# A change to a kernel

A Trainium2 kernel in raw Bass. Each change is traced through the code before it is run; then its result is given, and at the end why.

## The inputs

The reference program's inputs, by name, type and shape:

~~~text
L0_attn_x: float32 [4, 1024, 256]
L0_attn_Wc_down: float32 [256, 128]
L0_attn_Wq_up: float32 [128, 256]
L0_attn_Wkv_up: float32 [128, 32]
L0_attn_Wc_proj: float32 [256, 256]
L0_ffn_centroids: float32 [8, 256]
L0_ffn_ln_g: float32 [8, 256]
L0_ffn_ln_b: float32 [8, 256]
L0_ffn_W1: float32 [8, 256, 1024]
L0_ffn_b1: float32 [8, 1024]
L0_ffn_W2: float32 [8, 1024, 256]
L0_ffn_b2: float32 [8, 256]
~~~

## The kernel

This version passes the check below. Parts that the changes do not touch are left out, as marked.

~~~python
from contextlib import ExitStack
import concourse.bass as bass
import concourse.mybir as mybir
F32 = mybir.dt.float32
BF16 = mybir.dt.bfloat16
I32 = mybir.dt.int32
U32 = mybir.dt.uint32
ALU = mybir.AluOpType
ACT = mybir.ActivationFunctionType
AX = mybir.AxisListType.X
ds = bass.ds
P = 128
B, T, D = 4, 1024, 256
NTOK = B * T
NT = NTOK // P
TB = T // P
NH, HD = 16, 16
LAT = D // 2
GH = 4
NG = NH // GH
NQ = 512
QC = T // NQ
DC = D // P
EPS = 1e-5
SCALE = 1.0 / HD ** 0.5
LOWEST = -3.0e38
E, F = 8, 1024
FC = F // P
NPAR = 2 * DC + FC
NS = NT + E - 1
QPART = (0, 0, 0, 1, 1, 2)
KPART = (0, 1, 2, 0, 1, 0)
NR = len(QPART) * HD
KR = NR + 3
NB = B * NG
LATE = E - 2
STEPS = [(c, j, max(0, j - c * (NQ // P)) * P) for c in range(QC) for j in range((c + 1) * (NQ // P))]
DIAG = [s for s, (c, j, off) in enumerate(STEPS) if j >= c * (NQ // P)]
LAST = len(STEPS) - 1
C0 = NQ // P - 1
UNITS = [[(h, h + 1) for h in range(0, GH, 2)] if NQ - off > NQ // 2 else [tuple(range(GH))] for _, _, off in STEPS]
UNIT_AT = [sum(len(u) for u in UNITS[:s]) for s in range(len(STEPS) + 1)]
NU = UNIT_AT[-1]
RB = 4
RING = 3
def unit_of(bank, s):
    w = NQ - STEPS[s][2]
    if w > NQ // 2:
        return bank[:, :, 0:w]
    return bank.rearrange("p u q -> p (u q)")[:, 0:GH * w].rearrange("p (h q) -> p h q", h=GH)
BW = NQ // P
MS = GH * BW
def max_units(c):
    rows = [(h, i) for h in range(GH) for i in range(c * BW, (c + 1) * BW)]
    whole = [(h, i, k, NQ, (k + 1) * BW == i + 1) for h, i in rows for k in range((i + 1) // BW)]
    rests = [(h, i, (i + 1) // BW, (i + 1) % BW * P, True) for h, i in rows if (i + 1) % BW]
    pairs = []
    while rests:
        one = rests.pop(0)
        mate = next(k for k, two in enumerate(rests) if two[3] == NQ - one[3])
        pairs.append([one, rests.pop(mate)])
    return [[m] for m in whole] + pairs
SETS = [max_units(c) for c in range(QC)]
MAXES = SETS[0] + SETS[1]
NM = len(MAXES)
SET_FIRST = [0, len(SETS[0])]
SET_LAST = [len(SETS[0]) - 1, NM - 1]
M_STEPS = 4
FIRST = ("k0", "k1", "q00", "q01", "q10", "q11")
PIECES = {"q00": (0, 2), "q01": (0, 6), "k0": (1, 2), "k1": (1, 5), "q10": (2, 2), "q11": (2, 6)}
ORDER = list(PIECES)
VALUES_AT = (1, 8)
KEYS_AT = (1, 9)
def piece_no(b, name):
    return b * len(FIRST) + (ORDER if b else FIRST).index(name)
LEAD = 38
EARLY = 22
MLAT = 5
def schedule():
    cols = [0.0]
    for n in range(NB):
        for s, (_, _, off) in enumerate(STEPS):
            for heads in UNITS[s]:
                cols.append(cols[-1] + len(heads) * (NQ - off) / NQ)
    c0 = cols[UNIT_AT[C0 + 1]]
    def reached(x):
        return EARLY + x * (c0 + LEAD - EARLY) / c0 if x < c0 else x + LEAD
    marks = []
    for r in range(NB):
        for n in range(NM):
            marks.append((NM * r + n, ("max", r, n)))
        for c in range(QC):
            marks.append((NM * r + SET_LAST[c] + MLAT + 0.5, ("m", r, c)))
    marks.append((SET_LAST[0] + 0.3, ("values", 0, None)))
    for b in range(1, B):
        for name, (g, s) in PIECES.items():
            marks.append((reached(cols[NU * (NG * (b - 1) + g) + UNIT_AT[s]]) + 0.2, ("piece", b, name)))
        g, s = VALUES_AT
        marks.append((reached(cols[NU * (NG * (b - 1) + g) + UNIT_AT[s]]) + 0.2, ("values", b, None)))
    marks.sort(key=lambda m: m[0])
    events = [e for _, e in marks]
    at = [sum(v < reached(x) for v, _ in marks) for x in cols]
    return events, at
EVENTS, EVENT_AT = schedule()
DONE = []
# ... lines 106 to 110 left out
DONE_AT = [DONE.index(event) + 1 for event in range(len(EVENTS))]
def beyond(t, start):
    return not isinstance(t, int) or t > start
def inside(t, end):
    return not isinstance(t, int) or t < end
def past(eng, sem, n):
    if beyond(n, 0):
        eng.wait_ge(sem, n)
def alone(eng, spare):
    eng.sem_inc(spare, 1)
def build(nc, x, Wc_down, Wq_up, Wkv_up, Wc_proj, centroids, ln_g, ln_b, W1, b1, W2, b2, out):
    nc.disable_value_cache = True
    with ExitStack() as ctx:
        sb = lambda name, shape, dt=F32: ctx.enter_context(nc.sbuf_tensor(name, shape, dt))
        sem = lambda name: ctx.enter_context(nc.semaphore(name))
        x1_rows = nc.dram_tensor("x1_rows", (NTOK, D), F32, kind="Internal").ap()
        W1s = sb("W1s", [P, DC, E * F])
        ident = sb("ident", [P, P])
        identb = sb("identb", [P, P], BF16)
        eps = sb("eps", [P, 1])
        IDX = sb("IDX", [P, NS], I32)
        EX = sb("EX", [P, NS], I32)
# ... lines 133 to 137 left out
        Y = sb("Y", [P, NT * D])
        attention(nc, eps, spare, x, Wc_down, Wq_up, Wkv_up, ident, identb, Y, W1s, w1_v, w1_in)
        with ExitStack() as fctx:
            W2s = fctx.enter_context(nc.sbuf_tensor("W2s", [P, E, FC * D], F32))
            PT = fctx.enter_context(nc.sbuf_tensor("PT", [P, NPAR, E], F32))
            route(nc, spare, x, Wc_proj, centroids, (ln_g, ln_b, b1), ident, eps, Y, W1s, w1_v, w1_in,
                  W2s, w2_v, w2_in, x1_rows, IDX, EX, PT)
            experts(nc, spare, b2, ident, eps, Y, W1s, w1_in, W2s, w2_in, x1_rows, IDX, EX, PT, out)
def attention(nc, eps, spare, x, Wc_down, Wq_up, Wkv_up, ident, identb, Y, W1s, w1_v, w1_in):
    with ExitStack() as ctx:
        sb = lambda name, shape, dt=F32: ctx.enter_context(nc.sbuf_tensor(name, shape, dt))
        sem = lambda name: ctx.enter_context(nc.semaphore(name))
        psum = lambda name, shape, dt=F32: ctx.enter_context(nc.psum_tensor(name, shape, dt))
        causal = sb("causal", [P, NQ])
        LT = sb("LT", [P, NTOK])
        Wq = sb("Wq", [P, D])
        WqT = sb("WqT", [P, NG, HD, GH])
        Wkv = sb("Wkv", [P, 2 * HD])
        Q = sb("Q", [P, NG, QC, GH, NQ], BF16)
        K = [sb(f"K{k}", [P, T], BF16) for k in range(2)]
        V = [sb(f"V{k}", [P, TB, HD, 2]) for k in range(2)]
        T1, T2, T3 = (sb(f"T{k}", [P, 2, T], BF16) for k in (1, 2, 3))
        K1, K2, K3 = (sb(f"KP{k}", [HD, T], BF16) for k in (1, 2, 3))
        R1 = sb("R1", [P, NQ])
        MP = [sb(f"MP{k}", [P, QC + 1, MS]) for k in range(2)]
        mx = sb("mx", [P, MS])
        mr = sb("mr", [P, 2, MS])
        NMX = [sb(f"NMX{c}", [P, 3, MS], BF16) for c in range(QC)]
        MT = [sb(f"MT{c}", [3 * MS, P], BF16) for c in range(QC)]
        junk = sb("junk", [P, 2, NQ], BF16)
        masks_made = sem("masks_made")
        w_in = sem("w_in")
        wq_turned = sem("wq_turned")
        ones_set = sem("ones_set")
        eps_set = sem("eps_set")
        with ExitStack() as c2:
            sb2 = lambda name, shape, dt=F32: c2.enter_context(nc.sbuf_tensor(name, shape, dt))
            ps2 = lambda name, shape, dt=F32: c2.enter_context(nc.psum_tensor(name, shape, dt))
            sem2 = lambda name: c2.enter_context(nc.semaphore(name))
            QT = 4
            W = QT * D
            X = Y
            XN = [sb2(f"XN{k}", [P, QT, D]) for k in range(2)]
            XT = [sb2(f"XT{k}", [P, DC, QT * P]) for k in range(2)]
# ... lines 182 to 201 left out
            def passes(eng, step):
                for t in range(N1):
                    step(t, t % 2)
            @block.sync
            def _(sp):
                for t in range(N1):
                    sp.dma_start(X[:, t * W:(t + 1) * W].rearrange("p (i d) -> p i d", d=D),
                                 xv[:, t * QT:(t + 1) * QT, :]).then_inc(x_in[t], 16)
                    if t == 1:
                        sp.dma_start(Wd[:, :, :], Wc_down.rearrange("(c p) n -> p c n", p=P)).then_inc(w_in, 16)
                        sp.dma_start(Wq[:, :], Wq_up[:, :]).then_inc(w_in, 16)
                        sp.dma_start(Wkv[:, :], Wkv_up[:, :]).then_inc(w_in, 16)
                for e in range(LATE):
                    sp.dma_start(W1s[:, :, e * F:(e + 1) * F], w1_v[e]).then_inc(w1_in, 16)
            @block.gpsimd
            def _(pool):
                pool.memset(ident[:, :], 0.0).then_inc(masks_made, 1)
                pool.memset(identb[:, :], 0.0).then_inc(masks_made, 1)
                pool.memset(causal[:, :], 0.0).then_inc(masks_made, 1)
                pool.wait_ge(masks_made, 3)
                for m in (ident, identb):
                    pool.affine_select(out=m[:, :], in_=m[:, :], compare_op=ALU.not_equal, fill=1.0, base=0,
                                       pattern=[[-1, P]], channel_multiplier=1).then_inc(masks_made, 1)
                m = causal[:, NQ - P:NQ]
                pool.affine_select(out=m, in_=m, compare_op=ALU.is_ge, fill=LOWEST, base=0,
                                   pattern=[[-1, P]], channel_multiplier=1).then_inc(masks_made, 1)
                for k in range(2):
                    pool.memset(K[k][:, :], 1.0).then_inc(ones_set, 1)
                    pool.memset(V[k][:, :, :, :], 1.0).then_inc(ones_set, 1)
                    pool.memset(MP[k][:, :, :], LOWEST).then_inc(ones_set, 1)
                pool.wait_ge(w_in, 48)
                pool.tensor_copy(WqT[:, :, :, :], Wq[:, :].rearrange("p (g h d) -> p g d h", g=NG, h=GH))\
                    .then_inc(wq_turned, 1)
# ... lines 235 to 237 left out
                def x_of(t, i):
                    return X[:, ds(t * W + i * D, D)]
                def statistics(t, k):
                    dve.wait_ge(x_in[t], 16)
                    alone(dve, spare)
                    for i in range(QT):
                        last = dve.bn_stats(st[k][:, i, :], x_of(t, i))
                    last.then_inc(stats, 1)
                    dve.wait_ge(stats, t + 1)
                    past(dve, xn_ready, QT * (t - 1))
                    alone(dve, spare)
                    for i in range(QT):
                        last = dve.bn_aggr(mv[k][:, i, :], st[k][:, i, :])
                    last.then_inc(aggr, 1)
                def inverse(t, k):
                    dve.wait_ge(sd_ready, t + 1)
                    dve.reciprocal(rs[k][:, :], sd[k][:, :]).then_inc(rstd, 1)
                def step(t, k):
                    more = inside(t, N1 - 1)
                    if more:
                        statistics(t + 1, 1 - k)
                    dve.wait_ge(rstd, t + 1)
                    past(dve, xt_ready, t)
                    for i in range(QT):
                        dve.tensor_scalar(XN[k][:, i, :], x_of(t, i), mv[k][:, i, 0:1], rs[k][:, i:i + 1],
                                          ALU.subtract, ALU.mult).then_inc(xn_ready, 1)
                    if more:
                        inverse(t + 1, 1 - k)
# ... lines 266 to 273 left out
                def down(t, k):
                    pe.wait_ge(xt_copied, DC * (t + 1))
                    pe.wait_ge(lt_copied, t + 1)
                    for c in range(DC):
                        mm = pe.matmul(ltp[k][:, :], Wd[:, c, :], XT[k][:, c, :], start=c == 0, stop=c == DC - 1)
                    mm.then_inc(lt_ready, 1)
                def step(t, k):
                    for i in range(QT):
                        pe.wait_ge(xn_ready, QT * t + i + 1)
                        for c in range(DC):
                            last = pe.transpose(xtp[k][:, c, i * P:(i + 1) * P], XN[k][:, i, c * P:(c + 1) * P],
                                                ident[:, :])
                    last.then_inc(xt_ready, 1)
                    if beyond(t, 0):
                        down(t - 1, 1 - k)
# ... lines 289 to 294 left out
                def root(t, k):
                    act.wait_ge(aggr, t + 1)
                    act.activation(sd[k][:, :], mv[k][:, :, 1], ACT.Sqrt, bias=eps[:, :]).then_inc(sd_ready, 1)
                def latent(t, k):
                    act.wait_ge(lt_ready, t + 1)
                    act.activation(LT[:, ds(t * (QT * P), QT * P)], ltp[k][:, :], ACT.Copy).then_inc(lt_copied, 1)
                def step(t, k):
                    if inside(t, N1 - 1):
                        root(t + 1, 1 - k)
                    act.wait_ge(xt_ready, t + 2)
                    for c in range(DC):
                        act.activation(XT[k][:, c, :], xtp[k][:, c, :], ACT.Copy).then_inc(xt_copied, 1)
                    if beyond(t, 0):
                        latent(t - 1, 1 - k)
# ... lines 309 to 311 left out
        PR = [sb(f"PR{k}", [P, GH, NQ]) for k in range(RB - 1)]
        late = [W1s[:, c, LATE * F:E * F].rearrange("p (h q) -> p h q", h=GH) for c in range(DC)]
        PR.append(late[0])
        OS, DEN = [late[1][:, c, :] for c in range(QC)], [late[1][:, QC + c, :] for c in range(QC)]
        RC = [sb(f"RC{c}", [P, 2 * GH * NQ // P]) for c in range(QC)]
        den_rows = nc.dram_tensor("den_rows", (QC, 2 * GH, NQ), F32, kind="Internal").ap()
        YT = Y[:, :].rearrange("p (c t) -> p c t", c=DC)
        ST = [psum(f"ST{k}", [P, 2, NQ]) for k in range(2)]
        ring = [psum(f"ring{k}", [P, NQ]) for k in range(RING)]
        OB = psum("OB", [P, NQ])
        first_ready = sem("first_ready")
        ring_ready = sem("ring_ready")
        ring_done = sem("ring_done")
# ... lines 325 to 345 left out
        def parts(name):
            c = int(name[-1])
            if name[0] == "k":
                return [t[:, c * NQ:(c + 1) * NQ] for t in (K1, K2, K3)]
            return [t[:, int(name[1]), c * NQ:(c + 1) * NQ] for t in (T1, T2, T3)]
        def rows_of(name):
            return HD if name[0] == "k" else P
        def first_room(name):
            i = FIRST.index(name)
            bank = ST[i // 2][:, i % 2, :] if i < 4 else ring[i - 4][:, :]
            return bank[0:rows_of(name), :], PR[i // GH][0:rows_of(name), i % GH, :]
        def parts_sent(eng, b, name):
            if name[0] == "k":
                eng.wait_ge(k_in, 16 * len(QPART) * b)
            else:
                for g in (2 * int(name[1]), 2 * int(name[1]) + 1):
                    eng.wait_ge(q_in[g], 16 * QC * len(QPART) * b)
        def wide(n, c):
            return n >= NB - 2 and c == QC - 1
        @block.tensor
        def _(pe):
            def weights(name):
                if name[0] == "k":
                    return Wkv[:, 0:HD]
                half = 2 * int(name[1])
                return WqT[:, half:half + 2, :, :].rearrange("p g d h -> p (g d h)")
            def piece(b, name, bank):
                c = int(name[-1])
                return pe.matmul(bank, weights(name), LT[:, b * T + c * NQ:b * T + (c + 1) * NQ], start=True, stop=True)
            def values(b, bank):
                for j in range(TB):
                    last = pe.matmul(bank[:, j * HD:(j + 1) * HD], LT[:, b * T + j * P:b * T + (j + 1) * P],
                                     Wkv[:, HD:2 * HD], start=True, stop=True)
                return last
            def neg_max(r, c, bank):
                pe.wait_ge(nmx_ready, QC * r + c + 1)
                return pe.transpose(bank[0:3 * MS, 0:P // 2].bitcast(BF16), NMX[c][:, :, :], identb[:, :])
            def maxes(r, n, bank):
                b, g = divmod(r, NG)
                if n == 0:
                    pe.wait_ge(k_in, 16 * len(QPART) * (b + 1))
                    pe.wait_ge(q_in[g], 16 * QC * len(QPART) * (b + 1))
                at = 0
                for h, i, k, w, _ in MAXES[n]:
                    last = pe.matmul(bank[:, at:at + w], Q[0:NR, g, i // BW, h, i % BW * P:(i % BW + 1) * P],
                                     K[b % 2][0:NR, k * NQ:k * NQ + w], start=True, stop=True)
                    at += w
                return last
            def event(k):
                kind, a, b = EVENTS[k]
                if k >= RING:
                    pe.wait_ge(ring_done, DONE_AT[k - RING])
                bank = ring[k % RING]
                if kind == "max":
                    last = maxes(a, b, bank)
                elif kind == "m":
                    last = neg_max(a, b, bank)
                elif kind == "values":
                    last = values(a, bank)
                else:
                    last = piece(a, b, bank[0:rows_of(b), :])
                last.then_inc(ring_ready, 1)
# ... lines 408 to 420 left out
            def pv(pair):
                for t in (2 * pair, 2 * pair + 1):
# ... lines 423 to 425 left out
                    if s in DIAG:
                        pe.wait_ge(masked, len(DIAG) * n + DIAG.index(s) + 1)
                    if j == 0:
                        pe.wait_ge(o_copied, QC * n + c)
                    if s == 0 and n % NG == 0:
                        pe.wait_ge(ring_done, DONE_AT[EVENTS.index(("values", n // NG, None))])
                    for h in range(GH):
                        last = pe.matmul(OB[32 * h:32 * h + 32, off:NQ], V[n // NG % 2][:, j, :, :].rearrange("p d u -> p (d u)"),
# ... lines 434 to 437 left out
            for name in FIRST:
                piece(0, name, first_room(name)[0]).then_inc(first_ready, 1)
            pe.wait_ge(resid, len(FIRST))
            for k in range(EVENT_AT[0]):
                event(k)
# ... lines 443 to 453 left out
        def _(act):
            def first(name):
                act.wait_ge(first_ready, FIRST.index(name) + 1)
                act.activation(parts(name)[0], first_room(name)[0], ACT.Copy).then_inc(part1, 1)
            def first2(name):
                act.wait_ge(resid, FIRST.index(name) + 1)
                act.activation(parts(name)[1], first_room(name)[1], ACT.Copy).then_inc(part2, 1)
            def second(b, name):
                act.wait_ge(ring_done, DONE_AT[EVENTS.index(("piece", b, name))])
                parts_sent(act, b, name)
                act.activation(parts(name)[1], R1[0:rows_of(name), :], ACT.Copy).then_inc(part2, 1)
            def out_copy(n, c):
                act.wait_ge(pv_done, (len(STEPS) * n + (LAST if c else C0)) // 2 + 1)
                past(act, o_out[c], 32 * n)
                act.activation(OS[c], OB[:, :], ACT.Copy).then_inc(o_copied, 1)
            first(FIRST[0])
            for name, last in zip(FIRST[1:], FIRST):
                first(name)
                first2(last)
            first2(FIRST[-1])
            act.wait_ge(part3, len(FIRST))
            for n in range(NB):
                b, g = divmod(n, NG)
                for s, (c, j, off) in enumerate(STEPS):
                    t = len(STEPS) * n + s
                    for u in range(UNIT_AT[s], UNIT_AT[s + 1]):
                        heads = UNITS[s][u - UNIT_AT[s]]
                        act.wait_ge(st_ready, NU * n + u + 1)
                        if u == UNIT_AT[s] and t >= RB:
                            act.wait_ge(pv_done, (t - RB) // 2 + 1)
                        act.activation(PR[t % RB][:, heads[0]:heads[-1] + 1, off:NQ], unit_of(ST[(NU * n + u) % 2], s),
                                       ACT.Exp, scale=SCALE).then_inc(exp_done, 1)
                    if s == 2 and n:
                        out_copy(n - 1, 1)
                    if s == C0 + 3:
                        out_copy(n, 0)
                    for name in PIECES:
                        if (g, s - 1) == PIECES[name] and b < B - 1:
                            second(b + 1, name)
            out_copy(NB - 1, 1)
        @block.vector
        def _(dve):
            def first(name):
                bank, left = first_room(name)
                dve.wait_ge(part1, FIRST.index(name) + 1)
                dve.tensor_tensor(left, bank, parts(name)[0], ALU.subtract).then_inc(resid, 1)
            def piece(k, b, name):
                parts_sent(dve, b, name)
                dve.tensor_copy(parts(name)[0], ring[k % RING][0:rows_of(name), :]).then_inc(part1, 1)
            def residual(k):
                _, b, name = EVENTS[k]
                dve.wait_ge(part1, piece_no(b, name) + 1)
                dve.wait_ge(part3, piece_no(b, name))
                rows = rows_of(name)
                dve.tensor_tensor(R1[0:rows, :], ring[k % RING][0:rows, :], parts(name)[0], ALU.subtract)\
                   .then_inc(ring_done, 1)
            def values(k, b):
                v = ring[k % RING][:, 0:TB * HD].rearrange("p (j d) -> p j d", j=TB)
                past(dve, pv_done, len(STEPS) * NG * (b - 1) // 2)
                dve.tensor_copy(V[b % 2][:, :, :, 0], v).then_inc(ring_done, 1)
            def max_rows(k, r, c):
                b, g = divmod(r, NG)
                if r:
                    dve.wait_ge(m_in[(r - 1) % NG][c], 16 * ((r - 1) // NG + 1))
                dve.tensor_copy(MT[c][:, :], ring[k % RING][0:3 * MS, 0:P // 2].bitcast(BF16)).then_inc(ring_done, 1)
            def take_max(k, r, n):
                done = DONE_AT[k]
                chunks = MAXES[n]
                if n in SET_FIRST and r >= 2:
                    dve.wait_ge(nmx_ready, QC * (r - 2) + SET_FIRST.index(n) + 1)
                if any(chunk[-1] for chunk in chunks):
                    past(dve, ring_done, done - 2)
                at = 0
                for h, i, key, w, diag in chunks:
                    c = i // BW
                    dst = MP[r % 2][:, c + key, h * BW + i % BW:h * BW + i % BW + 1]
                    src = ring[k % RING][:, at:at + w]
                    if diag:
                        op = dve.tensor_tensor_reduce(junk[:, done % 2, at:at + w], src, causal[:, NQ - w:NQ], 1.0, LOWEST,
                                                      ALU.add, ALU.max, dst)
                    else:
                        op = dve.tensor_reduce(dst, src, AX, ALU.max)
                    at += w
                op.then_inc(ring_done, 1)
            def merge(k, r):
                dve.wait_ge(ring_done, DONE_AT[k])
                past(dve, nmx_ready, QC * r)
                dve.tensor_tensor(mx[:, :], MP[r % 2][:, 1, :], MP[r % 2][:, 2, :], ALU.max).then_inc(merged, 1)
            def inverse(n, c):
                dve.wait_ge(o_out[c], 32 * (n + 1))
                den = DEN[c] if wide(n, c) else RC[c][:, :]
                dve.reciprocal(den, den).then_inc(inverted, 1)
            def events(lo, hi):
# ... lines 547 to 576 left out
        def _(pool):
            def third(b, name, left):
                pool.wait_ge(part2, piece_no(b, name) + 1)
                if b:
                    parts_sent(pool, b, name)
                _, p2, p3 = parts(name)
                pool.tensor_tensor(p3, left, p2, ALU.subtract).then_inc(part3, 1)
            def split_max(r, c):
                k = EVENTS.index(("max", r, SET_LAST[c]))
                pool.wait_ge(ring_done, DONE_AT[k])
                if r:
                    pool.wait_ge(ring_ready, EVENTS.index(("m", r - 1, c)) + 1)
# ... lines 589 to 593 left out
                def then(op):
                    step[0] += 1
                    op.then_inc(m_step, 1)
                    pool.wait_ge(m_step, base + step[0])
# ... lines 598 to 602 left out
                then(pool.tensor_tensor(mr[:, 1, :], mr[:, 0, :], n1, ALU.add))
                pool.tensor_scalar(n2, mr[:, 1, :], -1.0, None, ALU.mult).then_inc(nmx_ready, 1)
            def normalise(n, c):
                b, g = divmod(n, NG)
                if wide(n, c):
                    pool.wait_ge(inverted, n // 2 * QC + c + 1)
                else:
                    pool.wait_ge(den_in[c], 16 * (n // 2 + 1))
                y = YT[:, g // 2, b * T + c * NQ:b * T + (c + 1) * NQ]
                pool.tensor_tensor(y, y, DEN[c], ALU.mult).then_inc(normed, 1)
            def splits(lo, hi):
                for k in range(lo, hi):
                    kind, r, n = EVENTS[k]
                    if kind == "max" and n in SET_LAST:
                        split_max(r, SET_LAST.index(n))
# ... lines 618 to 620 left out
            for n in range(NB):
                b, g = divmod(n, NG)
                for s in range(len(STEPS)):
                    t = len(STEPS) * n + s
                    if s in DIAG:
# ... lines 626 to 629 left out
                        pool.affine_select(out=p, in_=p, compare_op=ALU.is_ge, fill=0.0, base=0,
                                           pattern=[[0, GH], [1, P]], channel_multiplier=-1).then_inc(masked, 1)
                    splits(EVENT_AT[NU * n + UNIT_AT[s]], EVENT_AT[NU * n + UNIT_AT[s + 1]])
                    for name in PIECES:
# ... lines 634 to 642 left out
        def _(sp):
            def made(b, name, part):
                sp.wait_ge((part1, part2, part3)[part], piece_no(b, name) + 1)
            def send_keys(b):
                for r, part in sorted(enumerate(KPART), key=lambda row: row[1]):
                    made(b, "k1", part)
                    sp.dma_start(K[b % 2][r * HD:(r + 1) * HD, :], (K1, K2, K3)[part][:, :]).then_inc(k_in, 16)
            def send_queries(b, g):
                half, quarter = divmod(g, 2)
                rows = slice(quarter * GH * HD, (quarter + 1) * GH * HD)
                for r, part in enumerate(QPART):
                    made(b, f"q{half}1", part)
                    for c in range(QC):
                        sp.dma_start(Q[r * HD:(r + 1) * HD, g, c, :, :].rearrange("d h q -> d (h q)"),
                                     (T1, T2, T3)[part][rows, half, c * NQ:(c + 1) * NQ]).then_inc(q_in[g], 16)
            def send_max(r, c):
                b, g = divmod(r, NG)
                sp.wait_ge(ring_done, DONE_AT[EVENTS.index(("m", r, c))])
                sp.dma_start(Q[NR:NR + 3, g, c, :, :].rearrange("a h q -> a (h q)"), MT[c][:, :]).then_inc(m_in[g][c], 16)
            def send_out(n, c):
                b, g = divmod(n, NG)
                sp.wait_ge(o_copied, QC * n + c + 1)
                rows = slice(g % 2 * GH * HD, (g % 2 + 1) * GH * HD)
                y = YT[rows, g // 2, b * T + c * NQ:b * T + (c + 1) * NQ]
                sp.dma_start(y, OS[c][0:P:2, :]).then_inc(o_out[c], 16)
                if wide(n, c):
                    sp.wait_ge(normed, (n // 2 - 1) * QC + c + 1)
                    sp.dma_start(DEN[c][rows, :], OS[c][1:P:2, :]).then_inc(o_out[c], 16)
                else:
                    past(sp, den_out[c], 16 * (n // 2))
                    sp.dma_start(RC[c][rows, :], OS[c][1:P:2 * HD, :]).then_inc(o_out[c], 16)
            def store_den(n, c):
                sp.wait_ge(inverted, n // 2 * QC + c + 1)
                past(sp, den_in[c], 16 * (n // 2))
                sp.dma_start(den_rows[c], RC[c][:, :]).then_inc(den_out[c], 16)
            def spread_den(n, c):
                sp.wait_ge(den_out[c], 16 * (n // 2 + 1))
                past(sp, normed, (n // 2 - 1) * QC + c + 1)
                sp.dma_start(DEN[c], den_rows[c].unsqueeze(1).broadcast_to([2 * GH, HD, NQ])).then_inc(den_in[c], 16)
            def sends(lo, hi):
                for k in range(lo, hi):
                    kind, r, c = EVENTS[k]
                    if kind == "m":
                        send_max(r, c)
# ... lines 687 to 718 left out
def route(nc, spare, x, Wc_proj, centroids, params, ident, eps, Y, W1s, w1_v, w1_in, W2s, w2_v, w2_in, x1_rows,
          IDX, EX, PT):
    with ExitStack() as ctx:
        sb = lambda name, shape, dt=F32: ctx.enter_context(nc.sbuf_tensor(name, shape, dt))
        sem = lambda name: ctx.enter_context(nc.semaphore(name))
        psum = lambda name, shape, dt=F32: ctx.enter_context(nc.psum_tensor(name, shape, dt))
        QT = 4
        NQD = NT // QT
        CT = sb("CT", [P, DC, E])
        ef = sb("ef", [P, NT])
        G = sb("G", [E, NPAR * P])
# ... lines 730 to 736 left out
        with ExitStack() as c2:
            sb2 = lambda name, shape, dt=F32: c2.enter_context(nc.sbuf_tensor(name, shape, dt))
            sem2 = lambda name: c2.enter_context(nc.semaphore(name))
            ps2 = lambda name, shape, dt=F32: c2.enter_context(nc.psum_tensor(name, shape, dt))
            YT = Y[:, :].rearrange("p (c t) -> p c t", c=DC)
            Wp = sb2("Wp", [P, DC, D])
            Cn = sb2("Cn", [E, D])
            X = [sb2(f"XQ{k}", [P, QT, D]) for k in range(2)]
            XA = sb2("XA", [P, QT, D])
            XF = sb2("XF", [P, QT, D])
            XFT = sb2("XFT", [P, DC, QT * P])
# ... lines 748 to 779 left out
            ROOT = 5
            TOP = 2 * QT + 2
            def steps(eng, step):
                for t in range(NQD):
                    step(t, t % 2)
            block = c2.enter_context(nc.Block())
            @block.sync
            def _(sp):
# ... lines 788 to 803 left out
                for part in params:
                    sp.dma_start(G[:, at:at + part.shape[1]], part[:, :]).then_inc(par_in, 16)
                    at += part.shape[1]
                for k in range(2):
# ... lines 808 to 833 left out
                def project(t, k):
                    past(pe, xa_ready, QT * (t - 1))
                    for i in range(QT):
                        for c in range(DC):
                            mm = pe.matmul(pj[k][:, i, :], YT[:, c, (t * QT + i) * P:(t * QT + i + 1) * P], Wp[:, c, :],
                                           start=c == 0, stop=c == DC - 1)
                    mm.then_inc(pj_ready, 1)
                def turn_x(t):
                    pe.wait_ge(xf_ready, t + 1)
                    for c in range(DC):
                        for i in range(QT):
                            last = pe.transpose(xtp[c][:, i * P:(i + 1) * P], XF[:, i, c * P:(c + 1) * P], ident[:, :])
                    last.then_inc(xft_ready, 1)
                def logits(t):
                    pe.wait_ge(xft_copied, DC * (t + 1))
                    past(pe, top, TOP * (t - 1) + 2)
                    for i in range(QT):
                        for c in range(DC):
                            mm = pe.matmul(lgp[:, i * E:(i + 1) * E], XFT[:, c, i * P:(i + 1) * P], CT[:, c, :],
                                           start=c == 0, stop=c == DC - 1)
                    mm.then_inc(lg_ready, 1)
                def step(t, k):
                    if inside(t + 2, NQD):
                        project(t + 2, k)
                    turn_x(t)
                    logits(t)
# ... lines 860 to 865 left out
                def xft(t):
                    act.wait_ge(xft_ready, t + 1)
                    past(act, lg_ready, t)
                    for c in range(DC):
                        act.activation(XFT[:, c, :], xtp[c][:, :], ACT.Copy).then_inc(xft_copied, 1)
                def roots(t, lo, hi):
                    act.wait_ge(aggr, t + 2)
                    act.activation(sd[:, lo:hi], mv[:, lo:hi, 1], ACT.Sqrt, bias=eps[:, :]).then_inc(sd_ready, 1)
                def apply(t, k):
                    act.wait_ge(shifted, t + 1)
                    past(act, x1_ready, QT * t)
                    for i in range(QT):
                        act.activation(XA[:, i, :], pj[k][:, i, :], ACT.Identity, scale=nt[0][:, i:i + 1],
                                       bias=shift[:, i:i + 1]).then_inc(xa_ready, 1)
                def step(t, k):
                    more = inside(t, NQD - 1)
                    roots(t, 0 if more else QT, 2 * QT)
                    if more:
                        apply(t + 1, 1 - k)
                    xft(t)
# ... lines 886 to 889 left out
            def _(dve):
# ... lines 891 to 893 left out
                def argmax(t, stage):
# ... lines 895 to 899 left out
                    if stage == 1:
                        dve.wait_ge(top, base + 1)
                        alone(dve, spare)
                        for i in range(QT):
                            dve.max(m8[:, i, :], lg[:, i, :]).then_inc(top, 1)
                    if stage == 2:
                        dve.wait_ge(top, base + 1 + QT)
# ... lines 907 to 909 left out
                    if stage == 3:
                        dve.wait_ge(top, base + 1 + 2 * QT)
                        dve.tensor_copy(ef[:, ds(t * QT, QT)], i8[:, :, 0]).then_inc(top, 1)
                def step(t, k, lo=0, hi=2 * QT, seen=True):
                    if seen:
                        argmax(t - 2, 0)
# ... lines 916 to 939 left out
                    dve.scalar_tensor_tensor(out=nt[0][:, lo:hi], in0=mv[:, lo:hi, 1], scalar=EPS, in1=rs[:, lo:hi],
                                             op0=ALU.add, op1=ALU.mult).then_inc(root, 1)
                    dve.wait_ge(root, n + 2)
                    dve.tensor_tensor(nt[1][:, lo:hi], nt[0][:, lo:hi], rs[:, lo:hi], ALU.mult).then_inc(root, 1)
                    dve.wait_ge(root, n + 3)
                    dve.tensor_scalar(nt[2][:, lo:hi], nt[1][:, lo:hi], -0.5, 1.5, ALU.mult, ALU.add).then_inc(root, 1)
                    dve.wait_ge(root, n + 4)
                    dve.tensor_tensor(nt[0][:, lo:hi], nt[2][:, lo:hi], rs[:, lo:hi], ALU.mult).then_inc(root, 1)
                    dve.wait_ge(root, n + 5)
                    def apply(dst, src, j):
                        return dve.tensor_scalar(dst, src, mv[:, j, 0:1], nt[0][:, j:j + 1], ALU.subtract, ALU.mult)
                    if lo == 0:
# ... lines 952 to 969 left out
        with ExitStack() as c3:
            sb3 = lambda name, shape, dt=F32: c3.enter_context(nc.sbuf_tensor(name, shape, dt))
            sem3 = lambda name: c3.enter_context(nc.semaphore(name))
            ps3 = lambda name, shape, dt=F32: c3.enter_context(nc.psum_tensor(name, shape, dt))
            iota = sb3("iota", [P, P])
            part = sb3("part", [P, 1])
            OH = sb3("OH", [P, NT, E], BF16)
# ... lines 977 to 989 left out
            OB = sb3("OBs", [P, NT, P], BF16)
            OA = sb3("OAs", [P, NT, 3 * NS], BF16)
# ... lines 992 to 1006 left out
            OBT = 8
# ... lines 1008 to 1010 left out
            def _(pe):
# ... lines 1012 to 1017 left out
                oh = OH[:, :, :].rearrange("p t e -> p e t")
                pe.matmul(pfx[:, :], below[:, :], oh, start=True, stop=True).then_inc(counts, 1)
                pe.matmul(tot[:, :], ones[:, :], oh, start=True, stop=True).then_inc(counts, 1)
                pe.wait_ge(oa_ready, 3)
                for t in range(NT):
# ... lines 1023 to 1029 left out
                def then(ins):
                    n[0] += 1
                    ins.then_inc(rt, 1)
                    dve.wait_ge(rt, n[0])
                def over(ap, shape, axis):
                    return ap.unsqueeze(axis).broadcast_to(shape)
# ... lines 1036 to 1089 left out
def experts(nc, spare, b2, ident, eps, Y, W1s, w1_in, W2s, w2_in, x1_rows, IDX, EX, PT, out):
    with ExitStack() as ctx:
        sb = lambda name, shape, dt=F32: ctx.enter_context(nc.sbuf_tensor(name, shape, dt))
        sem = lambda name: ctx.enter_context(nc.semaphore(name))
        psum = lambda name, shape, dt=F32: ctx.enter_context(nc.psum_tensor(name, shape, dt))
        RING = 8
        FH = F // NQ
        b2s = sb("b2s", [P, E * D])
        XG = sb("XG", [P, D])
        X1, XF = Y[:, 0:RING * D], Y[:, RING * D:2 * RING * D]
        XN = sb("XNf", [P, D])
        XNT = sb("XNT", [P, DC, P])
        WS = sb("WS", [P, DC, F])
        HT = [sb(f"HT{k}", [P, FC, P]) for k in range(2)]
# ... lines 1104 to 1106 left out
        O = sb("O", [P, D])
# ... lines 1108 to 1141 left out
        AHEAD = 4
        block = ctx.enter_context(nc.Block())
        def expert(eng, t):
            return eng.value_load(EX[0:1, ds(t, 1)], min_val=0, max_val=E - 1)
        def norms_of(t):
            have = [k for k, u in enumerate((t + AHEAD, t + AHEAD - 1, t - 1)) if 0 <= u < NS]
            return have[0], have[-1] + 1
        def steps(eng, step, first, end):
            for t in range(first):
                step(t, t % 2)
            with eng.Fori(0, (end - first) // 2) as t2:
                for i in range(first, first + 2):
                    step(2 * t2 + i, i % 2)
            for t in range(first + (end - first) // 2 * 2, NS):
                step(t, t % 2)
        def ring(buf, t):
            return buf[:, ds((t % RING) * D, D)]
        @block.sync
        def _(sp):
            sp.dma_start(b2s[:, :], b2.rearrange("(u e) d -> u (e d)", u=1).broadcast_to([P, E * D])).then_inc(b2_in, 16)
        @block.gpsimd
        def _(pool):
            pool.memset(XG[:, :], 0.0).then_inc(zeroed, 1)
            pool.wait_ge(zeroed, 1)
            def gather(t):
                pool.wait_ge(x1_kept, t)
                alone(pool, spare)
                pool.tensor_copy(ig[:, :], IDX[:, ds(t, 1)]).then_inc(ig_set, 1)
                pool.wait_ge(ig_set, t - RING + 2)
                alone(pool, spare)
                pool.indirect_dma_start(out=XG[:, :], out_offset=None, in_=x1_rows[:, :],
                                        in_offset=bass.IndirectOffsetOnAxis(ap=ig[:, :], axis=0),
                                        bounds_check=NTOK - 1, oob_is_err=False).then_inc(gathered, 16)
            def keep(t):
                pool.wait_ge(gathered, 16 * (t - RING + 1))
                alone(pool, spare)
                pool.tensor_copy(ring(X1, t), XG[:, :]).then_inc(x1_kept, 1)
            def scatter(t):
                past(pool, scattered, 16 * t)
                alone(pool, spare)
                pool.tensor_copy(io[:, :], IDX[:, ds(t, 1)]).then_inc(io_set, 1)
                pool.wait_ge(io_set, t + 1)
                pool.wait_ge(o_ready, t + 1)
                alone(pool, spare)
                pool.indirect_dma_start(out=out.rearrange("b t d -> (b t) d"),
                                        out_offset=bass.IndirectOffsetOnAxis(ap=io[:, :], axis=0),
                                        in_=O[:, :], in_offset=None,
                                        bounds_check=NTOK - 1, oob_is_err=False).then_inc(scattered, 16)
            pool.tensor_copy(ig0[:, :], IDX[:, 0:RING]).then_inc(ig_set, 1)
            pool.wait_ge(ig_set, 1)
            for t in range(RING):
                pool.indirect_dma_start(out=X1[:, t * D:(t + 1) * D], out_offset=None, in_=x1_rows[:, :],
                                        in_offset=bass.IndirectOffsetOnAxis(ap=ig0[:, t:t + 1], axis=0),
                                        bounds_check=NTOK - 1, oob_is_err=False).then_inc(first_x[t], 16)
            for t in range(RING):
                pool.wait_ge(first_x[t], 16)
# ... lines 1198 to 1211 left out
            def turn_x(t):
                pe.wait_ge(xn_ready, t + 1)
                past(pe, xnt_ready, DC * t)
                for c in range(DC):
                    last = pe.transpose(xp[:, c * P:(c + 1) * P], XN[:, c * P:(c + 1) * P], ident[:, :])
                last.then_inc(xt_ready, 1)
            def up(t, k):
                pe.wait_ge(xnt_ready, DC * (t + 1))
                for i in range(FH):
                    pe.wait_ge(ws_ready, FH * t + i + 1)
                    for f in range(FC // FH):
                        at = (i * (FC // FH) + f) * P
                        for c in range(DC):
                            mm = pe.matmul(hp[k][i][:, f, :], WS[:, c, at:at + P], XNT[:, c, :],
                                           start=c == 0, stop=c == DC - 1)
                    mm.then_inc(h_ready, 1)
            def down(t, k, e):
                past(pe, z0_ready, t)
                pe.wait_ge(relued, FC * (t + 1))
                for f in range(FC):
                    mm = pe.matmul(yp[:, :], HT[k][:, f, :], W2s[:, ds(e, 1), f * D:(f + 1) * D],
                                   start=f == 0, stop=f == FC - 1)
                mm.then_inc(y_ready, 1)
            def step(t, k):
                e = expert(pe, t)
                if inside(t + 1, NS):
                    up(t + 1, 1 - k)
                if inside(t + 2, NS):
                    turn_x(t + 2)
                down(t, k, e)
# ... lines 1242 to 1247 left out
            def roots(t, lo, hi):
                act.wait_ge(aggr, t + AHEAD + 1)
                act.activation(sd[:, lo:hi], mv[:, lo:hi, 1], ACT.Sqrt, bias=eps[:, :]).then_inc(rooted, 1)
            def copy_w(t):
                e = expert(act, t)
                for i in range(FH):
                    past(act, h_ready, FH * (t - 1) + i + 1 if beyond(t, 0) else 0)
                    act.activation(WS[:, :, i * NQ:(i + 1) * NQ], W1s[:, :, ds(e * F + i * NQ, NQ)], ACT.Copy)\
                       .then_inc(ws_ready, 1)
            def relu(t, k):
                e = expert(act, t)
                past(act, y_ready, t - 1)
                for i in range(FH):
                    act.wait_ge(h_ready, FH * t + i + 1)
                    for f in range(FC // FH):
                        ff = i * (FC // FH) + f
                        act.activation(HT[k][:, ff, :], hp[k][i][:, f, :], ACT.Relu,
                                       bias=PT[:, 2 * DC + ff, ds(e, 1)]).then_inc(relued, 1)
            def step(t, k):
                roots(t, *(norms_of(t) if isinstance(t, int) else (0, 3)))
                if inside(t + 2, NS):
                    copy_w(t + 2)
                if inside(t + 1, NS):
                    relu(t + 1, 1 - k)
# ... lines 1272 to 1280 left out
        def _(dve):
            def affine(t, e):
                dve.wait_ge(xt_ready, t + 1)
                past(dve, h_ready, FH * t)
                for c in range(DC):
                    dve.tensor_scalar(XNT[:, c, :], xp[:, c * P:(c + 1) * P], PT[:, c, ds(e, 1)],
                                      PT[:, DC + c, ds(e, 1)], ALU.mult, ALU.add).then_inc(xnt_ready, 1)
            def step(t, lo, hi, turn=True):
                k = t + AHEAD
                a, b, c = t + AHEAD, t + AHEAD - 1, t - 1
                if hi == 3:
# ... lines 1292 to 1294 left out
                    dve.wait_ge(y_ready, c + 1)
                    dve.tensor_tensor(z0[:, :], yp[:, :], b2s[:, ds(e * D, D)], ALU.add).then_inc(z0_ready, 1)
                turned = expert(dve, t + 2) if turn else None
                if lo == 0:
# ... lines 1299 to 1307 left out
                if hi == 3:
                    dve.wait_ge(z0_ready, c + 1)
                    past(dve, on_ready, c)
                    dve.tensor_tensor(z1[:, :], z0[:, :], ring(XF, c), ALU.add).then_inc(z1_ready, 1)
                    dve.wait_ge(z1_ready, c + 1)
                    alone(dve, spare)
# ... lines 1314 to 1324 left out
                dve.wait_ge(inverted, k + 1)
                def apply(i, dst, src):
                    return dve.tensor_scalar(dst, src, mv[:, i, 0:1], rs[:, i:i + 1], ALU.subtract, ALU.mult)
                if hi == 3:
                    past(dve, o_ready, c)
                    apply(2, on[:, :], z1[:, :]).then_inc(on_ready, 1)
                if lo == 0:
                    apply(0, ring(XF, a), ring(X1, a)).then_inc(xf_ready, 1)
                if lo <= 1 < hi:
                    past(dve, xt_ready, b)
# ... lines 1335 to 1345 left out
_INS = ['L0_attn_x', 'L0_attn_Wc_down', 'L0_attn_Wq_up', 'L0_attn_Wkv_up', 'L0_attn_Wc_proj', 'L0_ffn_centroids',
        'L0_ffn_ln_g', 'L0_ffn_ln_b', 'L0_ffn_W1', 'L0_ffn_b1', 'L0_ffn_W2', 'L0_ffn_b2']
_OUTS = [((4, 1024, 256), 'float32')]
def kernel(**inputs):
# ... lines 1350 to 1355 left out
    for name in _INS:
        a = _np.ascontiguousarray(inputs[name])
        arrays[f"in_{name}_dram"] = a
        args.append(nc.dram_tensor(f"in_{name}_dram", a.shape, _mybir.dt.from_np(a.dtype), kind="ExternalInput").ap())
    for i, (shape, dtype) in enumerate(_OUTS):
        dt = _mybir.dt.from_np(_np.dtype(dtype))
        args.append(nc.dram_tensor(f"out_{i}_dram", shape, dt, kind="ExternalOutput").ap())
# ... lines 1363 to 1367 left out
~~~

## The check

Each version is built for the chip and then run in the instruction-level simulator with its race detector on. The run must end, and the outputs must be finite and agree with the reference within bounds. A version can fail by a data race, a semaphore race, a deadlock, NaN or inf, wrong values, a read of memory that it has not written, or a refusal by the build. The simulator fills memory that was never written with NaN and refuses most reads of bytes that still belong to an earlier tile.

## Change 1, to the kernel above

~~~diff
--- before.py
+++ after.py
@@ -54,12 +54,11 @@
     rows = [(h, i) for h in range(GH) for i in range(c * BW, (c + 1) * BW)]
     whole = [(h, i, k, NQ, (k + 1) * BW == i + 1) for h, i in rows for k in range((i + 1) // BW)]
     rests = [(h, i, (i + 1) // BW, (i + 1) % BW * P, True) for h, i in rows if (i + 1) % BW]
-    pairs = []
-    while rests:
-        one = rests.pop(0)
-        mate = next(k for k, two in enumerate(rests) if two[3] == NQ - one[3])
-        pairs.append([one, rests.pop(mate)])
-    return [[m] for m in whole] + pairs
+    units = [[m] for m in whole]
+    for w in range(P, NQ, P):
+        alike = [m for m in rests if m[3] == w]
+        units += [alike[k:k + NQ // w] for k in range(0, GH, NQ // w)]
+    return units
 SETS = [max_units(c) for c in range(QC)]
 MAXES = SETS[0] + SETS[1]
 NM = len(MAXES)
@@ -148,7 +147,7 @@
         sb = lambda name, shape, dt=F32: ctx.enter_context(nc.sbuf_tensor(name, shape, dt))
         sem = lambda name: ctx.enter_context(nc.semaphore(name))
         psum = lambda name, shape, dt=F32: ctx.enter_context(nc.psum_tensor(name, shape, dt))
-        causal = sb("causal", [P, NQ])
+        causal = sb("causal", [P, P], BF16)
         LT = sb("LT", [P, NTOK])
         Wq = sb("Wq", [P, D])
         WqT = sb("WqT", [P, NG, HD, GH])
@@ -164,7 +163,6 @@
         mr = sb("mr", [P, 2, MS])
         NMX = [sb(f"NMX{c}", [P, 3, MS], BF16) for c in range(QC)]
         MT = [sb(f"MT{c}", [3 * MS, P], BF16) for c in range(QC)]
-        junk = sb("junk", [P, 2, NQ], BF16)
         masks_made = sem("masks_made")
         w_in = sem("w_in")
         wq_turned = sem("wq_turned")
@@ -222,7 +220,7 @@
                 for m in (ident, identb):
                     pool.affine_select(out=m[:, :], in_=m[:, :], compare_op=ALU.not_equal, fill=1.0, base=0,
                                        pattern=[[-1, P]], channel_multiplier=1).then_inc(masks_made, 1)
-                m = causal[:, NQ - P:NQ]
+                m = causal[:, :]
                 pool.affine_select(out=m, in_=m, compare_op=ALU.is_ge, fill=LOWEST, base=0,
                                    pattern=[[-1, P]], channel_multiplier=1).then_inc(masks_made, 1)
                 for k in range(2):
@@ -386,10 +384,12 @@
                     pe.wait_ge(k_in, 16 * len(QPART) * (b + 1))
                     pe.wait_ge(q_in[g], 16 * QC * len(QPART) * (b + 1))
                 at = 0
-                for h, i, k, w, _ in MAXES[n]:
+                for h, i, k, w, diag in MAXES[n]:
                     last = pe.matmul(bank[:, at:at + w], Q[0:NR, g, i // BW, h, i % BW * P:(i % BW + 1) * P],
-                                     K[b % 2][0:NR, k * NQ:k * NQ + w], start=True, stop=True)
+                                     K[b % 2][0:NR, k * NQ:k * NQ + w], start=True, stop=not diag)
                     at += w
+                    if diag:
+                        last = pe.matmul(bank[:, at - P:at], identb[:, :], causal[:, :], start=False, stop=True)
                 return last
             def event(k):
                 kind, a, b = EVENTS[k]
@@ -476,6 +476,8 @@
                 b, g = divmod(n, NG)
                 for s, (c, j, off) in enumerate(STEPS):
                     t = len(STEPS) * n + s
+                    if s == 2 and n:
+                        out_copy(n - 1, 1)
                     for u in range(UNIT_AT[s], UNIT_AT[s + 1]):
                         heads = UNITS[s][u - UNIT_AT[s]]
                         act.wait_ge(st_ready, NU * n + u + 1)
@@ -483,8 +485,6 @@
                             act.wait_ge(pv_done, (t - RB) // 2 + 1)
                         act.activation(PR[t % RB][:, heads[0]:heads[-1] + 1, off:NQ], unit_of(ST[(NU * n + u) % 2], s),
                                        ACT.Exp, scale=SCALE).then_inc(exp_done, 1)
-                    if s == 2 and n:
-                        out_copy(n - 1, 1)
                     if s == C0 + 3:
                         out_copy(n, 0)
                     for name in PIECES:
@@ -517,24 +517,13 @@
                     dve.wait_ge(m_in[(r - 1) % NG][c], 16 * ((r - 1) // NG + 1))
                 dve.tensor_copy(MT[c][:, :], ring[k % RING][0:3 * MS, 0:P // 2].bitcast(BF16)).then_inc(ring_done, 1)
             def take_max(k, r, n):
-                done = DONE_AT[k]
-                chunks = MAXES[n]
                 if n in SET_FIRST and r >= 2:
                     dve.wait_ge(nmx_ready, QC * (r - 2) + SET_FIRST.index(n) + 1)
-                if any(chunk[-1] for chunk in chunks):
-                    past(dve, ring_done, done - 2)
-                at = 0
-                for h, i, key, w, diag in chunks:
-                    c = i // BW
-                    dst = MP[r % 2][:, c + key, h * BW + i % BW:h * BW + i % BW + 1]
-                    src = ring[k % RING][:, at:at + w]
-                    if diag:
-                        op = dve.tensor_tensor_reduce(junk[:, done % 2, at:at + w], src, causal[:, NQ - w:NQ], 1.0, LOWEST,
-                                                      ALU.add, ALU.max, dst)
-                    else:
-                        op = dve.tensor_reduce(dst, src, AX, ALU.max)
-                    at += w
-                op.then_inc(ring_done, 1)
+                h, i, key, w, _ = MAXES[n][0]
+                heads = len(MAXES[n])
+                tops = MP[r % 2][:, i // BW + key, :].rearrange("p (h i) -> p h i", h=GH)
+                dve.tensor_reduce(tops[:, h:h + heads, i % BW], ring[k % RING][:, 0:heads * w].rearrange(
+                    "p (h q) -> p h q", h=heads), AX, ALU.max).then_inc(ring_done, 1)
             def merge(k, r):
                 dve.wait_ge(ring_done, DONE_AT[k])
                 past(dve, nmx_ready, QC * r)
~~~

### Trace

1. The diff, hunk by hunk.
- `max_units`: rests are grouped by equal width `w`; this alters SETS, MAXES, NM, SET_FIRST, SET_LAST, EVENTS, DONE_AT.
- `causal` becomes `[P, P]` BF16; `junk` is removed.
- `affine_select` now covers all of `causal`.
- PE `maxes`: a second matmul `identb` x `causal`, `start=False`, into `bank[:, at - P:at]` of a `ring` bank.
- ACT: `out_copy(n - 1, 1)` moves ahead of the exps of step 2; it touches OB, OS[1], `pv_done`, `o_out`, `o_copied`.
- DVE `take_max`: one `tensor_reduce` per unit; the wait `past(dve, ring_done, done - 2)` goes.

2. Units. BW = 4, GH = 4. For c = 0, `whole` holds i = 3, k = 0, diagonal, four heads: 4 units. Rests have widths 128, 256, 384 for i = 0, 1, 2, listed in order of h.
- w = 128: NQ // w = 4, one unit of heads 0..3, 512 columns.
- w = 256: two units of two heads, 512 columns.
- w = 384: four units of one head, 384 columns.
That gives 4 + 7 = 11, against 4 + 6 = 10 before. For c = 1, `whole` has i = 4, 5, 6 with k = 0 and i = 7 with k = 0, 1: 20 units, plus 7 = 27. NM goes from 36 to 38, SET_LAST = [10, 37], SET_FIRST = [0, 11]. Every unit fits one 512-column fp32 bank.

3. The reduce. Within a unit i, key and w are equal and the heads are consecutive, so `tops[:, h:h + heads, i % BW]` names columns `h * BW + i % BW`, as the old `dst` did. The plane `i // BW + key` equals the old `c + key`: 0, 1 or 2 of QC + 1 = 3. Input is `[128, heads, w]` from PSUM, output `[128, heads]` fp32 with step 4. Plane 2, i = 7 is written by the whole unit with k = 1, and i = 4..6 by the rests. All entries are written each round, with one `ring_done` increment per event as before.

4. Accumulation bits. Does a later `start=True` in the same bank spoil a diagonal sum? The Trainium skill, "PSUM — Partial Sum Buffer", states that a first matmul clears the bits of the whole bank but no data, that a later matmul adds where the bit is set, and that matmuls complete in program order. Unit w = 128: head 0 writes 0:128 with start, the mask matmul adds on 0:128; head 1 starts at 128:256, clearing the bits of 0:128, whose group has already stopped; its mask adds on 128:256. For w = 384 the mask lands on 256:384, for w = 512 on 384:512. Each group is closed before the next opens, so the sums survive. Both matmuls write all 128 partitions.

5. Mask values. `identb.T @ causal = causal`. The select keeps 0 where partition minus column is at least 0 and fills -3.0e38 elsewhere, which bf16 can hold (its largest value is about 3.39e38). The products 0 x (-3e38) are zero and the fp32 sum score + (-3e38) stays finite. Each row keeps its diagonal element, so the maximum is a true score. Both operands are bf16 in SBUF from partition 0. The mask matmul contracts over 128 rows and the score matmul over NR = 96, which exceeds a 64-row tile, so both start at row 0 of the full array.

6. Who orders PE's read of `causal`? Pool writes it with increment 6 of `masks_made`. PE's own wait is left out. The write lies in the first block, inside `c2`; `maxes` belongs to a later block. A printed chain also exists: Pool runs the select before `split_max`, but that covers only later events. For event 0 the order rests on the block boundary and on unprinted PE waits, since `pe.transpose(..., ident)` and `WqT` need Pool's `masks_made` and `wq_turned`, the latter issued after the select. The order is likely but not shown in full.

7. Removed wait. `ring_done >= done - 2` kept two writes of `junk[:, done % 2]` apart; `junk` is gone. Did it guard MP too? MP[r % 2] is rewritten at round r after `nmx_ready >= QC * (r - 2) + c + 1`. That count follows `split_max(r - 2, c)`, which waits `ring_done >= DONE_AT[k]` of the set's last unit, so the earlier writes and Pool's reads are complete. `merge` still waits for `DONE_AT[k]`. MP stays guarded without it.

8. The moved `out_copy(n - 1, 1)`. STEPS has 12 entries. The wait is `pv_done >= (12(n - 1) + 11) // 2 + 1 = 6n`: 6 for n = 1, 48 for n = 8, 90 for n = 15. This is the pair t = 12n - 2, 12n - 1, whose exps ACT issued earlier. The exp of s = 2 waits `(12n + 2 - 4) // 2 + 1 = 6n`, the same value, so no new `pv_done` demand arises. PE's `pv` at s = 0 waits `o_copied >= 2n`, which now arrives earlier; the count order (0,0), (0,1), (1,0) is unchanged. OB is next written only after that wait.
The other wait, `o_out[1] >= 32 (n - 1)`, needs `send_out(n - 2, 1)`, which needs `o_copied >= 2(n - 2) + 2`, given a round earlier. It could depend on exp (n, 2) only if SP placed that send a full round late; SP's loop is left out.

9. Schedule with NM = 38. Columns per round: 4 x (1 + .75 + .5 + .25) = 10 for c = 0, then 16 + 10 = 26, total 36. So `reached` advances 36 per round, while marks now advance 38. The constant LEAD = 38 was two above the old NM = 36. Do the "m" events still come before the scores that need them?
- ("m", r, 0) has mark 38r + 15.5. Round r starts at reached = 36r + 38 for r >= 1 (22 for r = 0). It is issued before the start when 2r < 22.5, so r <= 11. For r = 12 the mark is 471.5 and the start is 470: the event is not yet issued.
- ("m", r, 1) has mark 38r + 37 + 5.5 = 38r + 42.5. The c = 1 steps start at x = 36r + 10, reached = 36r + 48. It precedes them when 2r < 5.5, so r <= 2. For r = 3 the mark is 156.5 and reached is 156; `v < reached(x)` is false, so EVENT_AT at the first c = 1 unit of round 3 excludes it.
- Old code: 36r + 35 + 5.5 = 36r + 40.5 < 36r + 48 for every r, and 36r + 14.5 < 36r + 38.

10. Consequence. `send_max` waits for `ring_done` of ("m", r, c), writes rows `Q[NR:NR + 3, g, c]` and raises `m_in[g][c]`. The scores of (n, c) contract over KR = NR + 3 rows and need those rows. `neg_max` runs on PE's own queue. `scores` and PE's main loop are left out. If scores run one or two units ahead of the events, r = 3 already fails. If events run ahead by a unit, the lag grows by 2 columns each round: at r = 15 the mark is 612.5 against 588, and the final reached value is 576 + 38 = 614, so the event falls at the very end of the round. No small offset absorbs a lag of 24 columns. PE then waits on `m_in[g][1]` for an event that stands later in its own stream.

11. Weighing. Steps 3 to 8 close, apart from unprinted ordering in 6 and 8. Step 9 shows on printed lines that the max rows for c = 1 are scheduled after their first use from round 3 or soon after, on every schedule. With a wait on `m_in` before the scores, PE blocks for ever; without one it would be a race on Q, which the passing code's own need for those rows makes improbable. The forecast is a deadlock.

Verdict before the run: it deadlocks (chance of passing: 5 in 100).

### Result

The version deadlocked.

~~~text
DeadlockException: Deadlock detected!
simulate(): machine quiescent with 6 timeline(s) still parked — deadlock:
  Core 0: DVE waits for PE, PE waits for SP, SP waits for DVE.
  The program has branches, so an instruction said to be still to come may never run.
  Core 0: DVE is stuck at I-6234 (TensorReduce, kernel.py:525): ring_ready (Sem126) is 171 and must be >= 172. PE I-1490 (Matmult, kernel.py:392) would add 1, but comes 10 instructions after I-1479, where PE is stuck; 490 more instructions would add to it.
  Core 0: PE is stuck at I-1479 (EventSemaphore, just before kernel.py:418): m_in3_1 (Sem144) is 0 and must be >= 16. SP I-8477 (DMACopy, kernel.py:650) would add 16, but SP is stuck at it; 3 more instructions would add to it.
  Core 0: SP is stuck at I-8477 (DMACopy, kernel.py:650): ring_done (Sem127) is 171 and must be >= 173. DVE I-6234 (TensorReduce, kernel.py:525) would add 1, but DVE is stuck at it; 490 more instructions would add to it.
  Core 0: PL is stuck at I-7609 (EventSemaphore, just before kernel.py:589): ring_done (Sem127) is 171 and must be >= 179. DVE I-6234 (TensorReduce, kernel.py:525) would add 1, but DVE is stuck at it; 490 more instructions would add to it.
  Core 0: ACT is stuck at I-5042 (EventSemaphore, just before kernel.py:486): st_ready (Sem148) is 66 and must be >= 67. PE I-1481 (Matmult, kernel.py:418) would add 1, but comes 2 instructions after I-1479, where PE is stuck; 253 more instructions would add to it.
~~~

## Trying a fix

Step 9 found it, with step 10's consequence: PE waits at `m_in3_1` >= 16 for round 3, c = 1, while SP needs `ring_done` 173 and DVE waits for `ring_ready` 172, which PE adds ten instructions later. `reached` must advance NM per round.

~~~diff
--- before.py
+++ after.py
@@ -73,5 +73,5 @@
 def piece_no(b, name):
     return b * len(FIRST) + (ORDER if b else FIRST).index(name)
-LEAD = 38
+LEAD = NM + 2
 EARLY = 22
 MLAT = 5
@@ -83,6 +83,7 @@
                 cols.append(cols[-1] + len(heads) * (NQ - off) / NQ)
     c0 = cols[UNIT_AT[C0 + 1]]
+    rate = NM / cols[NU]
     def reached(x):
-        return EARLY + x * (c0 + LEAD - EARLY) / c0 if x < c0 else x + LEAD
+        return EARLY + x * (c0 * rate + LEAD - EARLY) / c0 if x < c0 else x * rate + LEAD
     marks = []
     for r in range(NB):
~~~

The rate becomes 38/36, so marks and `reached` both advance 38 per round. Round r's c = 1 scores begin at 38r + 50.56, after the mark 38r + 42.5; its c = 0 start also stays ahead. Both lags stop growing. Pieces move with `reached` but interleave differently with maxima, and the left-out DONE and SP orders might object. Rounds beyond 3 have not run. No memory is added, so a pass is likely. Chance of passing: 87 in 100.

The patched version passed the check.

The pass confirms the schedule fault; the patched version was not run on a chip. Scaling `reached` cures it and keeps the whole change, with no added wait. "`reached` must advance NM per round" is too strict: what is needed is that each "m" event's mark lies below `reached` at the first scores that need it, in all 16 rounds. One common advance per round keeps that margin from shrinking, so slower marks would also do. `LEAD = NM + 2` restores the old margin of two, but no run tested it apart from `rate`.

## Why change 1 failed

The printed `schedule` counts an event at a score unit only if its mark is below that unit's `reached(x)`. If marks advance faster per round than `reached`, the margin shrinks every round, and it must last through all 16. Before the change NM and the columns per round were both 36, so the margin of 7.5 between `("m", r, 1)` and the c = 1 scores stayed constant from round to round. The change made the drift 2 per round and the starting margin 5.5, which is used up at r = 3. A chip would hang too (not run): the Trainium skill, "Debugging Trainium Hangs", lists unsatisfiable semaphore waits as a cause of hangs.

The trace in hindsight. Step 9 decided it and holds: its comparison at r = 3 names the event at which the run stopped.

Step 10 rested on the left-out `scores` and PE loop; the message shows that the wait on `m_in` exists and that round 3 is the first to fail. The second late event of step 9, `("m", r, 0)` from r = 12, was never reached by the failing run. In the patched version its mark is 38r + 15.5, against a round start of 38r + 40 for r >= 1.

Steps 6 and 8 rested on left-out lines, and step 5's "full array" on a guess. The patched version keeps the mask matmul and the moved `out_copy`, and the simulator reported no fault from them; the run does not show which tile size the matmuls used.

To carry over. When a change alters the number of units in a statically interleaved schedule, recompute the per-round stride of producer marks against consumer positions. Check the first, middle and last rounds for a producer that lands behind its consumer's wait in the same engine's stream.
